# A change to a kernel

A Trainium2 kernel in raw Bass. Each change is traced through the code before it is run; then its result is given, and at the end why.

## The kernel

This version passes the check below. Lines that stand in the diff are not repeated here, as marked.

~~~python
import concourse.bass as bass
from concourse import mybir
from contextlib import ExitStack
def modulated_linear_then_gru(
    nc: bass.Bass,
    x_cm: bass.AP,
    cond_cm: bass.AP,
    w_mod_cm: bass.AP,
    w_in_cm: bass.AP,
    w_rec_cm: bass.AP,
    w_out_cm: bass.AP,
    gate_bias: bass.AP,
    out_bias: bass.AP,
    out: bass.AP,
):
    fp32 = mybir.dt.float32
    bf16 = mybir.dt.bfloat16
    ALU = mybir.AluOpType
    ACT = mybir.ActivationFunctionType
    P = 128
    KC = x_cm.shape[1]
# ... lines 22 to 31 stand in the diff
    ctx = ExitStack()
# ... lines 33 to 48 stand in the diff
        bias_hi = sb("bias_hi", [96, 3, C], bf16)
        bias_rest = sb("bias_rest", [96, 3, C])
# ... lines 51 to 190 stand in the diff
            def own(ins):
# ... lines 192 to 374 stand in the diff
    import concourse.bacc as bacc
    from concourse.bass_utils import run_bass_kernel_spmd
    def channel_major(a):
        return np.ascontiguousarray(np.asarray(a).T.reshape(-1, 128, a.shape[0]).transpose(1, 0, 2))
    x = np.asarray(inputs["x"])
    nb, nt, nch = x.shape
    w = {g: (inputs[f"L1_cond_Wx{g}"], inputs[f"L1_cond_Wh{g}"]) for g in "rzh"}
    bias = np.zeros((96, 3, nch), x.dtype)
    for i, g in enumerate("rzh"):
        for row in (0, 32, 64):
            bias[row, i] = inputs[f"L1_cond_bx{g}"]
            bias[row + 1, i] = inputs[f"L1_cond_bh{g}"]
    arrays = {
        "x_cm": channel_major(x.transpose(1, 0, 2).reshape(nt * nb, nch)),
        "cond_cm": channel_major(inputs["cond_1024"]),
        "w_mod_cm": channel_major(np.asarray(inputs["L0_cond_weight"]).T),
        "w_in_cm": np.ascontiguousarray(np.stack([channel_major(w[g][0]) for g in "rzh"], 1)),
        "w_rec_cm": np.ascontiguousarray(np.stack([channel_major(w[g][1]) for g in "rzh"], 1)),
        "w_out_cm": channel_major(inputs["L1_cond_Whq"]),
        "gate_bias": bias,
        "out_bias": np.ascontiguousarray(np.asarray(inputs["L1_cond_bhq"]).reshape(-1, 128).T),
# ... lines 396 to 402 stand in the diff
~~~

## The check

Each version is built for the chip and then run in the instruction-level simulator with its race detector on. The run must end, and the outputs must be finite and agree with the reference within bounds. A version can fail by a data race, a semaphore race, a deadlock, NaN or inf, wrong values, a read of memory that it has not written, or a refusal by the build. The simulator fills memory that was never written with NaN and refuses most reads of bytes that still belong to an earlier tile.

## Change 1, to the kernel above

~~~diff
--- before.py
+++ after.py
@@ -22,10 +22,14 @@
     C = P * KC
     B = cond_cm.shape[2]
     T = x_cm.shape[2] // B
-    HALF = 8
-    HC = HALF * B
-    BLOCK = 2 * HALF
-    ITERS = T // BLOCK
+    BLOCK = 16
+    BC = BLOCK * B
+    BODY = 2 * BLOCK
+    ITERS = T // BODY
+    NB = T // BLOCK
+    GROUPS = 4
+    GC = T * B // GROUPS
+    PARTS = 3
     R, Z, G = 0, 1, 2
     EPS = 1e-8
     SCALE = float(C) ** -0.5
@@ -33,16 +37,18 @@
     with ctx:
         def sb(name, shape, dt=fp32):
             return ctx.enter_context(nc.sbuf_tensor(name, shape, dt))
-        def pb(name, shape):
-            return ctx.enter_context(nc.psum_tensor(name, shape, fp32))
+        def pb(name):
+            return ctx.enter_context(nc.psum_tensor(name, [P, 512], fp32))
         def sem(name):
             return ctx.enter_context(nc.semaphore(name))
         x = sb("x", [P, KC, T * B])
-        x1 = sb("x1", [P, KC, T * B])
+        x1 = sb("x1", [P, KC, (1 + NB + 1) * BC])
         cond = sb("cond", [P, KC, B])
         w_mod = sb("w_mod", [P, KC, C])
         w_in = sb("w_in", [P, 3, KC, C])
         w_rec = sb("w_rec", [P, 3, KC, C])
+        w_rest = sb("w_rest", [P, 3, KC, C])
+        w_part = [sb(f"w_part{i}", [P, 3, KC, C], bf16) for i in range(PARTS)]
         w_out = sb("w_out", [P, KC, C])
         bq = sb("bq", [P, KC])
         bias = sb("bias", [96, 3, C])
@@ -51,140 +57,137 @@
         bias_mid = sb("bias_mid", [96, 3, C], bf16)
         bias_rest2 = sb("bias_rest2", [96, 3, C])
         bias_parts = sb("bias_parts", [96, 3, C], bf16)
-        ones = sb("ones", [96, HC], bf16)
+        ones = sb("ones", [96, BC], bf16)
         ys = sb("ys", [P, KC, B])
         ys_sq = sb("ys_sq", [P, KC, B])
         w_mod_sq = sb("w_mod_sq", [P, KC, C])
         d_sq = sb("d_sq", [P, KC, B])
         minus_half = sb("minus_half", [P, KC, B])
         d = sb("d", [P, KC, B])
-        xs = sb("xs", [P, 2, KC, HALF, B])
-        lin = sb("lin", [P, 2, KC, HALF, B])
-        hidden = sb("hidden", [P, KC, BLOCK, B, 2])
+        xs = sb("xs", [P, KC, T, B])
+        lin = sb("lin", [P, KC, T, B])
+        hidden = sb("hidden", [P, KC, BODY, PARTS, B, 2])
+        r_hidden = sb("r_hidden", [P, KC, PARTS, B])
         r_gate = sb("r_gate", [P, KC, B])
+        z_sum = sb("z_sum", [P, KC, B])
+        z_pre = sb("z_pre", [P, KC, B])
         z_gate = sb("z_gate", [P, KC, B])
-        r_hidden = sb("r_hidden", [P, KC, B])
         scan_mul = sb("scan_mul", [P, KC, B, 2])
         scan_add = sb("scan_add", [P, KC, B, 2])
-        result = sb("result", [P, KC, BLOCK * B])
-        chunk_bank = [[pb(f"chunk_bank{p}{k}", [P, 512]) for k in range(KC)] for p in range(2)]
-        z_bank = [pb(f"z_bank{p}", [P, 512]) for p in range(2)]
-        y_bank = pb("y_bank", [P, 512])
-        lin_bank = pb("lin_bank", [P, 512])
+        result = sb("result", [P, 2, KC, BC])
+        hidden_bf = hidden[:, :, :, :, :, :].rearrange("p k s g b two -> p k s (g b two)").bitcast(bf16)
+        r_hidden_bf = r_hidden[:, :, :, :].rearrange("p k g b -> p k (g b)").bitcast(bf16)
+        def h_parts(k, slot, lo, hi):
+            return hidden_bf[:, k, slot, 4 * B * lo + 3:4 * B * hi:4]
+        def rh_parts(k, lo, hi):
+            return r_hidden_bf[:, k, 2 * B * lo + 1:2 * B * hi:2]
+        chunk_bank = [[pb(f"chunk_bank{p}{k}") for k in range(KC)] for p in range(2)]
+        z_bank = [pb(f"z_bank{p}") for p in range(2)]
+        z_rec_bank = pb("z_rec_bank")
+        y_bank = pb("y_bank")
+        lin_bank = [chunk_bank[1], [z_bank[1], y_bank]]
         def pre(parity, gate, m, lo, hi):
             if gate == Z:
-                return z_bank[parity][:, m * HC + lo * B:m * HC + hi * B]
-            at = 0 if gate == R else HC
+                return z_bank[parity][:, m * BC + lo * B:m * BC + hi * B]
+            at = 0 if gate == R else BC
             return chunk_bank[parity][m][:, at + lo * B:at + hi * B]
         ld_cond, ld_wmod, ld_bias, ld_bq = sem("ld_cond"), sem("ld_wmod"), sem("ld_bias"), sem("ld_bq")
-        ld_x = [sem(f"ld_x{i}") for i in range(4)]
+        ld_x = [sem(f"ld_x{i}") for i in range(GROUPS)]
         ld_win, ld_wrec, ld_wout = sem("ld_win"), sem("ld_wrec"), sem("ld_wout")
         dve_step = sem("dve_step")
+        ys_ready = sem("ys_ready")
         wsq_ready = sem("wsq_ready")
         dsq_ready = sem("dsq_ready")
         d_sq_ready = sem("d_sq_ready")
         exponent_ready = sem("exponent_ready")
         d_ready = sem("d_ready")
         bias_ready = sem("bias_ready")
-        ys_ready = sem("ys_ready")
+        part_ready = sem("part_ready")
+        rest_ready = sem("rest_ready")
         xs_ready = sem("xs_ready")
         linp_ready = sem("linp_ready")
         lin_ready = sem("lin_ready")
         x1_ready = sem("x1_ready")
         y_ready = sem("y_ready")
         res_ready = sem("res_ready")
-        stored = sem("stored")
+        stored = [sem(f"stored{q}") for q in range(2)]
         pre_r = [sem(f"pre_r{k}") for k in range(KC)]
-        pre_z = sem("pre_z")
+        rec_z = sem("rec_z")
         pre_g = [sem(f"pre_g{k}") for k in range(KC)]
         r_ready = [sem(f"r_ready{k}") for k in range(KC)]
         z_ready = sem("z_ready")
         g_ready = [sem(f"g_ready{k}") for k in range(KC)]
         rh_ready = [sem(f"rh_ready{k}") for k in range(KC)]
+        rh_rest = sem("rh_rest")
+        rh_rest2 = sem("rh_rest2")
+        z_summed = sem("z_summed")
+        pre_z = sem("pre_z")
         gates_ready = sem("gates_ready")
         h_ready = [sem(f"h_ready{k}") for k in range(KC)]
+        h_rest = sem("h_rest")
+        h_rest2 = sem("h_rest2")
         block = ctx.enter_context(nc.Block())
         @block.sync
         def _(sp):
-            quarter = T * B // 4
             sp.dma_start(cond[:, :, :], cond_cm).then_inc(ld_cond, 16)
-            sp.dma_start(x[:, :, 0:quarter], x_cm[:, :, 0:quarter]).then_inc(ld_x[0], 16)
-            sp.dma_start(w_in[:, :, :, :], w_in_cm).then_inc(ld_win, 16)
-            for i in range(1, 4):
-                at = slice(i * quarter, (i + 1) * quarter)
+            for q in range(2):
+                sp.sem_inc(stored[q], 16)
+            sp.dma_start(x[:, :, 0:GC], x_cm[:, :, 0:GC]).then_inc(ld_x[0], 16)
+            sp.dma_start(w_rec[:, :, :, :], w_rec_cm).then_inc(ld_wrec, 16)
+            for i in range(1, GROUPS):
+                at = slice(i * GC, (i + 1) * GC)
                 sp.dma_start(x[:, :, at], x_cm[:, :, at]).then_inc(ld_x[i], 16)
-            sp.wait_ge(res_ready, KC)
-            sp.dma_start(out[:, :, 0:HC], result[:, :, HC:2 * HC]).then_inc(stored, 16)
-            with sp.Fori(1, ITERS) as it:
-                sp.wait_ge(res_ready, it * (2 * KC) + KC)
-                sp.dma_start(out[:, :, bass.ds(it * (2 * HC) - HC, 2 * HC)], result[:, :, :]).then_inc(stored, 16)
-            sp.wait_ge(res_ready, ITERS * 2 * KC)
-            sp.dma_start(out[:, :, T * B - HC:T * B], result[:, :, 0:HC]).then_inc(stored, 16)
-            sp.wait_ge(stored, 16 * (ITERS + 1))
+            sp.dma_start(w_out[:, :, :], w_out_cm).then_inc(ld_wout, 16)
+            def store(n, parity):
+                sp.wait_ge(res_ready, (n + 1) * KC)
+                sp.dma_start(out[:, :, bass.ds(n * BC, BC)], result[:, 1 - parity, :, :]
+                             ).then_inc(stored[1 - parity], 16)
+            with sp.Fori(0, ITERS) as it:
+                for p in range(2):
+                    store(it * 2 + p, p)
+            store(NB, 0)
+            sp.wait_ge(stored[0], 16 + 16 * ITERS)
+            sp.wait_ge(stored[1], 16 + 16 * (ITERS + 1))
         @block.gpsimd
         def _(pool):
-            def scale_x(n, parity):
-                cols = bass.ds(n * HC, HC)
-                for k in range(KC):
-                    mul = nc.gpsimd.tensor_tensor(
-                        xs[:, parity, k, :, :], x[:, k, cols].rearrange("p (t b) -> p t b", b=B),
-                        ys[:, k, :].unsqueeze(1).to_broadcast([P, HALF, B]), ALU.mult)
-                mul.then_inc(xs_ready, 1)
-            def add_x(n, parity):
-                cols = bass.ds(n * HC, HC)
-                for k in range(KC):
-                    add = nc.gpsimd.tensor_tensor(
-                        x1[:, k, cols].rearrange("p (t b) -> p t b", b=B), lin[:, parity, k, :, :],
-                        x[:, k, cols].rearrange("p (t b) -> p t b", b=B), ALU.add)
-                add.then_inc(x1_ready, 1)
             nc.gpsimd.memset(minus_half[:, :, :], -0.5).then_inc(exponent_ready, 1)
+            nc.gpsimd.memset(x1[:, :, 0:BC], 0.0)
+            nc.gpsimd.memset(x1[:, :, (1 + NB) * BC:], 0.0).then_inc(x1_ready, 1)
             pool.wait_ge(exponent_ready, 1)
-            pool.wait_ge(ys_ready, 1)
-            pool.wait_ge(ld_x[0], 16)
-            scale_x(0, 0)
-            scale_x(1, 1)
             pool.wait_ge(d_sq_ready, 1)
             nc.gpsimd.tensor_tensor(d[:, :, :], d_sq[:, :, :], minus_half[:, :, :], ALU.pow).then_inc(d_ready, 1)
-            for n in range(2):
-                pool.wait_ge(lin_ready, n + 1)
-                add_x(n, n)
-            pool.wait_ge(linp_ready, 1)
-            scale_x(2, 0)
-            for i in range(1, 4):
-                pool.wait_ge(ld_x[i], 16)
-            def block_steps(it, last):
-                for p in range(2):
-                    n = it * 2 + p
-                    if not (last and p == 1):
-                        pool.wait_ge(linp_ready, n + 2)
-                        scale_x(n + 3, (p + 1) % 2)
-                    pool.wait_ge(lin_ready, n + 3)
-                    add_x(n + 2, p)
-            with pool.Fori(0, ITERS - 2) as it:
-                block_steps(it, False)
-            block_steps(ITERS - 2, True)
+            for i in range(GROUPS):
+                pool.wait_ge(lin_ready, i + 1)
+                for k in range(KC):
+                    add = nc.gpsimd.tensor_tensor(
+                        x1[:, k, BC + i * GC:BC + (i + 1) * GC],
+                        lin[:, k, :, :].rearrange("p t b -> p (t b)")[:, i * GC:(i + 1) * GC],
+                        x[:, k, i * GC:(i + 1) * GC], ALU.add)
+                add.then_inc(x1_ready, 1)
         @block.scalar
         def _(act):
             act.dma_start(w_mod[:, :, :], w_mod_cm).then_inc(ld_wmod, 16)
             act.dma_start(bias[:, :, :], gate_bias).then_inc(ld_bias, 16)
-            act.dma_start(w_rec[:, :, :, :], w_rec_cm).then_inc(ld_wrec, 16)
-            act.dma_start(w_out[:, :, :], w_out_cm).then_inc(ld_wout, 16)
+            act.dma_start(w_in[:, :, :, :], w_in_cm).then_inc(ld_win, 16)
             act.dma_start(bq[:, :], out_bias).then_inc(ld_bq, 16)
-            def step(it, s):
-                t = it * BLOCK + s
-                p, j = s // HALF, s % HALF
-                for k in range(KC):
-                    act.wait_ge(pre_r[k], t + 1)
-                    nc.scalar.activation(r_gate[:, k, :], pre(p, R, k, j, j + 1), ACT.Sigmoid).then_inc(r_ready[k], 1)
-                act.wait_ge(pre_z, t + 1)
-                zp = z_bank[p][:, 0:KC * HC].rearrange("p (k c) -> p k c", k=KC)[:, :, j * B:(j + 1) * B]
-                nc.scalar.activation(z_gate[:, :, :], zp, ACT.Sigmoid).then_inc(z_ready, 1)
-                for k in range(KC):
-                    act.wait_ge(pre_g[k], t + 1)
-                    nc.scalar.activation(scan_add[:, k, :, 0], pre(p, G, k, j, j + 1), ACT.Tanh).then_inc(g_ready[k], 1)
+            act.wait_ge(ld_wrec, 16)
+            nc.scalar.activation(w_part[0][:, :, :, :], w_rec[:, :, :, :], ACT.Copy).then_inc(part_ready, 1)
+            act.wait_ge(rest_ready, 1)
+            nc.scalar.activation(w_part[1][:, :, :, :], w_rest[:, :, :, :], ACT.Copy).then_inc(part_ready, 1)
             with act.Fori(0, ITERS) as it:
-                for s in range(BLOCK):
-                    step(it, s)
+                for s in range(BODY):
+                    t = it * BODY + s
+                    p, j = s // BLOCK, s % BLOCK
+                    for k in range(KC):
+                        act.wait_ge(pre_r[k], t + 1)
+                        nc.scalar.activation(r_gate[:, k, :], pre(p, R, k, j, j + 1),
+                                             ACT.Sigmoid).then_inc(r_ready[k], 1)
+                    act.wait_ge(pre_z, t + 1)
+                    nc.scalar.activation(z_gate[:, :, :], z_pre[:, :, :], ACT.Sigmoid).then_inc(z_ready, 1)
+                    for k in range(KC):
+                        act.wait_ge(pre_g[k], t + 1)
+                        nc.scalar.activation(scan_add[:, k, :, 0], pre(p, G, k, j, j + 1),
+                                             ACT.Tanh).then_inc(g_ready[k], 1)
         @block.vector
         def _(dve):
             done = [0]
@@ -192,183 +195,241 @@
                 done[0] += 1
                 ins.then_inc(dve_step, 1)
                 dve.wait_ge(dve_step, done[0])
+            def h_word(slot, part, k=slice(0, KC)):
+                return hidden[:, k, slot, part, :, 1]
+            def split_h(slot, t1):
+                for k in range(KC):
+                    dve.wait_ge(h_ready[k], t1)
+                nc.vector.tensor_tensor(h_word(slot, 1), h_word(slot, 0), h_high(slot, 0), ALU.subtract
+                                        ).then_inc(h_rest, 1)
+                dve.wait_ge(h_rest, t1)
+                nc.vector.tensor_tensor(h_word(slot, 2), h_word(slot, 1), h_high(slot, 1), ALU.subtract
+                                        ).then_inc(h_rest2, 1)
+            def h_high(slot, part):
+                return hidden_bf[:, :, slot, 4 * B * part + 3:4 * B * (part + 1):4]
             dve.wait_ge(ld_cond, 16)
             own(nc.vector.tensor_scalar(ys[:, :, :], cond[:, :, :], SCALE, None, ALU.mult))
-            nc.vector.tensor_copy(ys[:, :, :], ys[:, :, :]).then_inc(ys_ready, 1)
-            dve.wait_ge(ys_ready, 1)
-            own(nc.vector.tensor_tensor(ys_sq[:, :, :], ys[:, :, :], ys[:, :, :], ALU.mult))
-            for k in range(KC):
-                nc.vector.tensor_copy(hidden[:, k, BLOCK - 1, :, 1], cond[:, k, :]).then_inc(h_ready[k], 1)
+            nc.vector.tensor_tensor(ys_sq[:, :, :], ys[:, :, :], ys[:, :, :], ALU.mult).then_inc(ys_ready, 1)
             dve.wait_ge(ld_wmod, 16)
             nc.vector.tensor_tensor(w_mod_sq[:, :, :], w_mod[:, :, :], w_mod[:, :, :], ALU.mult).then_inc(wsq_ready, 1)
+            def scale_x(i):
+                dve.wait_ge(ld_x[i], 16)
+                steps = slice(i * T // GROUPS, (i + 1) * T // GROUPS)
+                for k in range(KC):
+                    mul = nc.vector.tensor_tensor(
+                        xs[:, k, steps, :], x[:, k, i * GC:(i + 1) * GC].rearrange("p (t b) -> p t b", b=B),
+                        ys[:, k, :].unsqueeze(1).to_broadcast([P, T // GROUPS, B]), ALU.mult)
+                mul.then_inc(xs_ready, 1)
+            def modulate(i):
+                dve.wait_ge(linp_ready, i + 1)
+                steps = slice(i * T // GROUPS, (i + 1) * T // GROUPS)
+                for k in range(KC):
+                    mul = nc.vector.tensor_tensor(
+                        lin[:, k, steps, :], lin_bank[i % 2][k][:, :].rearrange("p (t b) -> p t b", b=B),
+                        d[:, k, :].unsqueeze(1).to_broadcast([P, T // GROUPS, B]), ALU.mult)
+                mul.then_inc(lin_ready, 1)
+            scale_x(0)
+            own(nc.vector.memset(hidden[:, :, :, :, :, :], 0.0))
+            for k in range(KC):
+                nc.vector.tensor_copy(h_word(BODY - 1, 0, k), cond[:, k, :]).then_inc(h_ready[k], 1)
+            dve.wait_ge(dsq_ready, 1)
+            nc.vector.tensor_scalar(d_sq[:, :, :], z_rec_bank[:, 0:KC * B].rearrange("p (k b) -> p k b", k=KC),
+                                    EPS, None, ALU.add).then_inc(d_sq_ready, 1)
+            split_h(BODY - 1, 1)
             nc.vector.memset(scan_mul[:, :, :, :], 0.0)
             own(nc.vector.memset(ones[:, :], 1.0))
-            dve.wait_ge(dsq_ready, 1)
-            sums = lin_bank[:, 0:KC * B].rearrange("p (k b) -> p k b", k=KC)
-            nc.vector.tensor_scalar(d_sq[:, :, :], sums, EPS, None, ALU.add).then_inc(d_sq_ready, 1)
-            dve.wait_ge(ld_bias, 16)
-            own(nc.vector.tensor_copy(bias_hi[:, :, :], bias[:, :, :]))
-            own(nc.vector.tensor_tensor(bias_rest[:, :, :], bias[:, :, :], bias_hi[:, :, :], ALU.subtract))
-            own(nc.vector.tensor_copy(bias_mid[:, :, :], bias_rest[:, :, :]))
-            own(nc.vector.tensor_tensor(bias_rest2[:, :, :], bias_rest[:, :, :], bias_mid[:, :, :], ALU.subtract))
-            nc.vector.tensor_copy(bias_parts[0:32, :, :], bias_hi[0:32, :, :])
-            nc.vector.tensor_copy(bias_parts[32:64, :, :], bias_mid[32:64, :, :])
-            nc.vector.tensor_copy(bias_parts[64:96, :, :], bias_rest2[64:96, :, :]).then_inc(bias_ready, 1)
-            def modulate(n, parity):
-                prod = lin_bank[:, 0:KC * HC].rearrange("p (k t b) -> p k t b", k=KC, b=B)
-                dve.wait_ge(linp_ready, n + 1)
-                for k in range(KC):
-                    mul = nc.vector.tensor_tensor(
-                        lin[:, parity, k, :, :], prod[:, k, :, :],
-                        d[:, k, :].unsqueeze(1).to_broadcast([P, HALF, B]), ALU.mult)
-                mul.then_inc(lin_ready, 1)
-            def finish(n, parity, k):
-                at = HC * (1 - parity)
+            for i in range(1, GROUPS):
+                scale_x(i)
+                if i == 1:
+                    dve.wait_ge(d_ready, 1)
+                modulate(i - 1)
+                if i == 1:
+                    dve.wait_ge(ld_bias, 16)
+                    own(nc.vector.tensor_copy(bias_hi[:, :, :], bias[:, :, :]))
+                    own(nc.vector.tensor_tensor(bias_rest[:, :, :], bias[:, :, :], bias_hi[:, :, :], ALU.subtract))
+                    own(nc.vector.tensor_copy(bias_mid[:, :, :], bias_rest[:, :, :]))
+                    own(nc.vector.tensor_tensor(bias_rest2[:, :, :], bias_rest[:, :, :], bias_mid[:, :, :],
+                                                ALU.subtract))
+                    nc.vector.tensor_copy(bias_parts[0:32, :, :], bias_hi[0:32, :, :])
+                    nc.vector.tensor_copy(bias_parts[32:64, :, :], bias_mid[32:64, :, :])
+                    nc.vector.tensor_copy(bias_parts[64:96, :, :], bias_rest2[64:96, :, :]).then_inc(bias_ready, 1)
+                if i == 2:
+                    dve.wait_ge(part_ready, 1)
+                    nc.vector.tensor_tensor(w_rest[:, :, :, :], w_rec[:, :, :, :], w_part[0][:, :, :, :],
+                                            ALU.subtract).then_inc(rest_ready, 1)
+            modulate(GROUPS - 1)
+            dve.wait_ge(part_ready, 2)
+            nc.vector.tensor_tensor(w_part[2][:, :, :, :], w_rest[:, :, :, :], w_part[1][:, :, :, :],
+                                    ALU.subtract).then_inc(rest_ready, 1)
+            dve.wait_ge(ld_bq, 16)
+            def finish(it, n, parity, k):
+                if k == 0:
+                    dve.wait_ge(stored[1 - parity], it * 16 + 16)
                 nc.vector.scalar_tensor_tensor(
-                    out=result[:, k, at:at + HC], in0=y_bank[:, k * HC:(k + 1) * HC], scalar=bq[:, k:k + 1],
-                    in1=x1[:, k, bass.ds(n * HC, HC)], op0=ALU.add, op1=ALU.add).then_inc(res_ready, 1)
-            dve.wait_ge(d_ready, 1)
-            for n in range(2):
-                modulate(n, n)
-            dve.wait_ge(ld_bq, 16)
-            def block_steps(it, first, last):
-                for s in range(BLOCK):
-                    t = it * BLOCK + s
-                    p, j = s // HALF, s % HALF
+                    out=result[:, 1 - parity, k, :], in0=y_bank[:, k * BC:(k + 1) * BC], scalar=bq[:, k:k + 1],
+                    in1=x1[:, k, bass.ds(n * BC, BC)], op0=ALU.add, op1=ALU.add).then_inc(res_ready, 1)
+            with dve.Fori(0, ITERS) as it:
+                for s in range(BODY):
+                    t = it * BODY + s
+                    p, j = s // BLOCK, s % BLOCK
                     n = it * 2 + p
-                    before = (s - 1) % BLOCK
+                    before = (s - 1) % BODY
                     for k in range(KC):
-                        dve.wait_ge(h_ready[k], t + 1)
                         dve.wait_ge(r_ready[k], t + 1)
-                        nc.vector.tensor_tensor(r_hidden[:, k, :], r_gate[:, k, :], hidden[:, k, before, :, 1],
+                        nc.vector.tensor_tensor(r_hidden[:, k, 0, :], r_gate[:, k, :], h_word(before, 0, k),
                                                 ALU.mult).then_inc(rh_ready[k], 1)
-                    if j == 3 and not (last):
-                        modulate(n + 2, p)
-                    if j in (4, 5) and not (first and p == 0):
-                        if j == 4:
-                            dve.wait_ge(y_ready, n)
-                            if p == 0:
-                                dve.wait_ge(stored, it * 16)
-                            elif first:
-                                pass
-                        finish(n - 1, 1 - p, j - 4)
+                    dve.wait_ge(rh_ready[1], t + 1)
+                    nc.vector.tensor_tensor(r_hidden[:, :, 1, :], r_hidden[:, :, 0, :],
+                                            r_hidden_bf[:, :, 1:2 * B:2], ALU.subtract).then_inc(rh_rest, 1)
+                    dve.wait_ge(rh_rest, t + 1)
+                    nc.vector.tensor_tensor(r_hidden[:, :, 2, :], r_hidden[:, :, 1, :],
+                                            r_hidden_bf[:, :, 2 * B + 1:4 * B:2], ALU.subtract).then_inc(rh_rest2, 1)
+                    dve.wait_ge(rec_z, t + 1)
+                    nc.vector.tensor_reduce(
+                        z_sum[:, :, :],
+                        z_rec_bank[:, 0:KC * PARTS * B].rearrange("p (m g b) -> p m b g", m=KC, g=PARTS),
+                        axis=mybir.AxisListType.X, op=ALU.add).then_inc(z_summed, 1)
+                    dve.wait_ge(z_summed, t + 1)
+                    nc.vector.tensor_tensor(
+                        z_pre[:, :, :], z_sum[:, :, :],
+                        z_bank[p][:, 0:KC * BC].rearrange("p (m c) -> p m c", m=KC)[:, :, j * B:(j + 1) * B],
+                        ALU.add).then_inc(pre_z, 1)
+                    if j in (8, 9):
+                        if j == 8:
+                            dve.wait_ge(y_ready, n + 1)
+                        finish(it, n, p, j - 8)
                     dve.wait_ge(z_ready, t + 1)
-                    nc.vector.tensor_tensor(scan_add[:, :, :, 1], z_gate[:, :, :], hidden[:, :, before, :, 1],
-                                            ALU.mult).then_inc(gates_ready, 1)
+                    nc.vector.tensor_tensor(scan_add[:, :, :, 1], z_gate[:, :, :], h_word(before, 0),
+                                            ALU.mult)
                     nc.vector.tensor_scalar(scan_mul[:, :, :, 1], z_gate[:, :, :], -1.0, 1.0, ALU.mult,
                                             ALU.add).then_inc(gates_ready, 1)
-                    dve.wait_ge(gates_ready, 2 * t + 2)
+                    dve.wait_ge(gates_ready, t + 1)
                     for k in range(KC):
                         dve.wait_ge(g_ready[k], t + 1)
                         nc.vector.tensor_tensor_scan(
-                            hidden[:, k, s, :, :].rearrange("p b two -> p (b two)"),
+                            hidden[:, k, s, 0, :, :].rearrange("p b two -> p (b two)"),
                             scan_mul[:, k, :, :].rearrange("p b two -> p (b two)"),
                             scan_add[:, k, :, :].rearrange("p b two -> p (b two)"),
                             0.0, ALU.mult, ALU.add).then_inc(h_ready[k], 1)
-            block_steps(0, True, False)
-            with dve.Fori(1, ITERS - 1) as it:
-                block_steps(it, False, False)
-            block_steps(ITERS - 1, False, True)
-            dve.wait_ge(y_ready, 2 * ITERS)
-            dve.wait_ge(stored, ITERS * 16)
+                    split_h(s, t + 2)
+            dve.wait_ge(y_ready, NB + 1)
             for k in range(KC):
-                finish(2 * ITERS - 1, 1, k)
+                finish(ITERS, NB, 0, k)
         @block.tensor
         def _(pe):
-            def product(bank_cols, w, m, moving, first, last=True):
-                for k in range(KC):
-                    mm = nc.tensor.matmul(bank_cols, w[:, k, m * P:(m + 1) * P], moving(k),
+            def product(cols, w, m, moving, first):
+                for k in range(KC):
+                    mm = nc.tensor.matmul(cols, w[:, k, m * P:(m + 1) * P], moving(k),
                                           start=(first and k == 0), stop=True, skip_group_check=True)
                 return mm
-            def mod_product(parity, m):
-                return product(lin_bank[:, m * HC:(m + 1) * HC], w_mod, m,
-                               lambda k: xs[:, parity, k, :, :].rearrange("p t b -> p (t b)"), m == 0)
-            def in_product(n, parity, gate, m):
-                cols = pre(parity, gate, m, 0, HALF)
-                first = (gate == R) or (gate == Z and m == 0)
-                product(cols, w_in[:, gate, :, :], m, lambda k: x1[:, k, bass.ds(n * HC, HC)], first)
-                return nc.tensor.matmul(cols, bias_parts[:, gate, m * P:(m + 1) * P], ones[:, :],
-                                        start=False, stop=True, skip_group_check=True)
-            def out_product(parity, m):
-                return product(y_bank[:, m * HC:(m + 1) * HC], w_out, m,
-                               lambda k: hidden[:, k, parity * HALF:(parity + 1) * HALF, :, 1]
-                               .rearrange("p t b -> p (t b)"), m == 0)
-            def rec_tile(parity, gate, m, k, j, moving):
-                return nc.tensor.matmul(pre(parity, gate, m, j, j + 1), w_rec[:, gate, k, m * P:(m + 1) * P], moving,
-                                        start=False, stop=True, skip_group_check=True)
+            def in_tile(n, parity, gate, m, k):
+                first = k == 0 and (gate == R or (gate == Z and m == 0))
+                return nc.tensor.matmul(pre(parity, gate, m, 0, BLOCK), w_in[:, gate, k, m * P:(m + 1) * P],
+                                        x1[:, k, bass.ds((n + 1) * BC, BC)],
+                                        start=first, stop=True, skip_group_check=True)
+            def in_bias(parity, gate, m):
+                return nc.tensor.matmul(pre(parity, gate, m, 0, BLOCK), bias_parts[:, gate, m * P:(m + 1) * P],
+                                        ones[:, :], start=False, stop=True, skip_group_check=True)
+            def out_tile(parity, m, k):
+                return nc.tensor.matmul(y_bank[:, m * BC:(m + 1) * BC], w_out[:, k, m * P:(m + 1) * P],
+                                        hidden[:, k, parity * BLOCK:(parity + 1) * BLOCK, 0, :, 1],
+                                        start=(m == 0 and k == 0), stop=True, skip_group_check=True)
+            def rec(cols, gate, m, k, wp, moving, first=False):
+                return nc.tensor.matmul(cols, w_part[wp][:, gate, k, m * P:(m + 1) * P], moving,
+                                        start=first, stop=True, skip_group_check=True)
+            pe.wait_ge(ys_ready, 1)
             pe.wait_ge(wsq_ready, 1)
             for m in range(KC):
-                mm = product(lin_bank[:, m * B:(m + 1) * B], w_mod_sq, m, lambda k: ys_sq[:, k, :], m == 0)
+                mm = product(z_rec_bank[:, m * B:(m + 1) * B], w_mod_sq, m, lambda k: ys_sq[:, k, :], m == 0)
             mm.then_inc(dsq_ready, 1)
-            pe.wait_ge(d_sq_ready, 1)
-            for n in range(2):
-                pe.wait_ge(xs_ready, n + 1)
-                if n:
-                    pe.wait_ge(lin_ready, n)
+            pe.wait_ge(ld_wmod, 16)
+            for i in range(GROUPS):
+                pe.wait_ge(xs_ready, i + 1)
+                if i >= 2:
+                    pe.wait_ge(lin_ready, i - 1)
                 for m in range(KC):
-                    mm = mod_product(n, m)
+                    mm = product(lin_bank[i % 2][m][:, :], w_mod, m,
+                                 lambda k: xs[:, k, i * T // GROUPS:(i + 1) * T // GROUPS, :]
+                                 .rearrange("p t b -> p (t b)"), True)
                 mm.then_inc(linp_ready, 1)
-            pe.wait_ge(ld_win, 16)
-            pe.wait_ge(bias_ready, 1)
-            pe.wait_ge(x1_ready, 1)
-            for gate in (R, Z, G):
-                for m in range(KC):
-                    in_product(0, 0, gate, m)
-            pe.wait_ge(ld_wrec, 16)
+                if i == 1:
+                    pe.wait_ge(ld_win, 16)
+                    pe.wait_ge(bias_ready, 1)
+                    pe.wait_ge(x1_ready, 2)
+                    for gate in (R, Z, G):
+                        for m in range(KC):
+                            for k in range(KC):
+                                in_tile(0, 0, gate, m, k)
+                            in_bias(0, gate, m)
+            pe.wait_ge(lin_ready, GROUPS)
+            pe.wait_ge(x1_ready, 1 + GROUPS)
+            pe.wait_ge(part_ready, 2)
+            pe.wait_ge(rest_ready, 2)
             pe.wait_ge(ld_wout, 16)
-            def block_steps(it, first, last):
-                for s in range(BLOCK):
-                    t = it * BLOCK + s
-                    p, j = s // HALF, s % HALF
+            OUT_AT = {1: (0, 0), 2: (0, 1), 3: (1, 0), 4: (1, 1)}
+            IN_AT = {j: c for j, c in zip((0, 5, 6, 7, 8, 9, 10, 11, 12, 13, 14, 15),
+                                          [(g, m, k) for g in (R, Z, G) for m in range(KC) for k in range(KC)])}
+            FIRST_PART = ((0, 0), (1, 0), (0, 1), (1, 1))
+            with pe.Fori(0, ITERS) as it:
+                for s in range(BODY):
+                    t = it * BODY + s
+                    p, j = s // BLOCK, s % BLOCK
                     n = it * 2 + p
-                    before = (s - 1) % BLOCK
-                    pe.wait_ge(h_ready[0], t + 1)
-                    rec_tile(p, R, 0, 0, j, hidden[:, 0, before, :, 1])
-                    if not (first and s == 0):
-                        pe.wait_ge(g_ready[1], t)
-                    rec_tile(p, R, 1, 0, j, hidden[:, 0, before, :, 1])
-                    pe.wait_ge(h_ready[1], t + 1)
-                    rec_tile(p, R, 0, 1, j, hidden[:, 1, before, :, 1]).then_inc(pre_r[0], 1)
-                    rec_tile(p, R, 1, 1, j, hidden[:, 1, before, :, 1]).then_inc(pre_r[1], 1)
-                    for k in range(KC):
-                        for m in range(KC):
-                            mm = rec_tile(p, Z, m, k, j, hidden[:, k, before, :, 1])
-                    mm.then_inc(pre_z, 1)
-                    pe.wait_ge(rh_ready[0], t + 1)
-                    rec_tile(p, G, 0, 0, j, r_hidden[:, 0, :])
-                    pe.wait_ge(r_ready[1], t + 1)
-                    rec_tile(p, G, 1, 0, j, r_hidden[:, 0, :])
-                    pe.wait_ge(rh_ready[1], t + 1)
-                    rec_tile(p, G, 0, 1, j, r_hidden[:, 1, :]).then_inc(pre_g[0], 1)
-                    rec_tile(p, G, 1, 1, j, r_hidden[:, 1, :]).then_inc(pre_g[1], 1)
-                    if j < 2:
-                        if not last:
-                            if j == 0:
-                                pe.wait_ge(xs_ready, n + 3)
-                                pe.wait_ge(lin_ready, n + 2)
-                            mm = mod_product(p, j)
-                            if j == 1:
-                                mm.then_inc(linp_ready, 1)
-                    elif not (last and p == 1):
-                        if j == 2:
-                            pe.wait_ge(x1_ready, n + 2)
-                        gate, m = ((R, 0), (R, 1), (Z, 0), (Z, 1), (G, 0), (G, 1))[j - 2]
-                        in_product(n + 1, 1 - p, gate, m)
-                    if j in (0, 1) and not (first and p == 0):
-                        if j == 0 and not (first and p == 1):
-                            pe.wait_ge(res_ready, KC * (n - 1))
-                        mm = out_product(1 - p, j)
-                        if j == 1:
+                    before = (s - 1) % BODY
+                    for k, m in FIRST_PART:
+                        if m == 0:
+                            pe.wait_ge(h_ready[k], t + 1)
+                        for wp in range(PARTS):
+                            rec(pre(p, R, m, j, j + 1), R, m, k, wp, h_parts(k, before, 0, 1))
+                    pe.wait_ge(h_rest, t + 1)
+                    for m in range(KC):
+                        for k in range(KC):
+                            for wp in range(2):
+                                rec(pre(p, R, m, j, j + 1), R, m, k, wp, h_parts(k, before, 1, 2))
+                    pe.wait_ge(h_rest2, t + 1)
+                    for m in range(KC):
+                        for k in range(KC):
+                            mm = rec(pre(p, R, m, j, j + 1), R, m, k, 0, h_parts(k, before, 2, 3))
+                        mm.then_inc(pre_r[m], 1)
+                    for m in range(KC):
+                        for k in range(KC):
+                            for wp in range(3):
+                                mm = rec(z_rec_bank[:, m * PARTS * B:(m + 1) * PARTS * B], Z, m, k, wp,
+                                         h_parts(k, before, 0, PARTS), m == 0 and k == 0 and wp == 0)
+                    mm.then_inc(rec_z, 1)
+                    for k, m in FIRST_PART:
+                        if m == 0:
+                            pe.wait_ge(rh_ready[k], t + 1)
+                        for wp in range(PARTS):
+                            rec(pre(p, G, m, j, j + 1), G, m, k, wp, rh_parts(k, 0, 1))
+                    pe.wait_ge(rh_rest, t + 1)
+                    for m in range(KC):
+                        for k in range(KC):
+                            for wp in range(2):
+                                rec(pre(p, G, m, j, j + 1), G, m, k, wp, rh_parts(k, 1, 2))
+                    pe.wait_ge(rh_rest2, t + 1)
+                    for m in range(KC):
+                        for k in range(KC):
+                            mm = rec(pre(p, G, m, j, j + 1), G, m, k, 0, rh_parts(k, 2, 3))
+                        mm.then_inc(pre_g[m], 1)
+                    if j in OUT_AT:
+                        m, k = OUT_AT[j]
+                        if m == 0 and k == 0 and p == 1:
+                            pe.wait_ge(res_ready, n * KC)
+                        mm = out_tile(1 - p, m, k)
+                        if m == KC - 1 and k == KC - 1:
                             mm.then_inc(y_ready, 1)
-            block_steps(0, True, False)
-            with pe.Fori(1, ITERS - 1) as it:
-                block_steps(it, False, False)
-            block_steps(ITERS - 1, False, True)
+                    if j in IN_AT:
+                        gate, m, k = IN_AT[j]
+                        in_tile(n + 1, 1 - p, gate, m, k)
+                        if k == KC - 1:
+                            in_bias(1 - p, gate, m)
             for k in range(KC):
                 pe.wait_ge(h_ready[k], T + 1)
-            pe.wait_ge(res_ready, KC * (2 * ITERS - 1))
+            pe.wait_ge(res_ready, KC * NB)
             for m in range(KC):
-                mm = out_product(1, m)
+                for k in range(KC):
+                    mm = out_tile(1, m, k)
             mm.then_inc(y_ready, 1)
 def kernel(**inputs):
     import numpy as np
@@ -396,7 +457,7 @@
     }
     nc = bacc.Bacc("TRN2", target_bir_lowering=False, num_devices=1)
     args = [nc.dram_tensor(k, a.shape, mybir.dt.from_np(a.dtype), kind="ExternalInput").ap() for k, a in arrays.items()]
-    out = nc.dram_tensor("out_cm", (128, nch // 128, nt * nb), mybir.dt.from_np(x.dtype), kind="ExternalOutput").ap()
+    out = nc.dram_tensor("out_cm", (128, nch // 128, (nt + 16) * nb), mybir.dt.from_np(x.dtype), kind="ExternalOutput").ap()
     modulated_linear_then_gru(nc, *args, out)
     got = run_bass_kernel_spmd(nc, [arrays], core_ids=[0]).results[0]["out_cm"]
-    return np.ascontiguousarray(got.reshape(128, nch // 128, nt, nb).transpose(3, 2, 1, 0).reshape(nb, nt, nch))
+    return np.ascontiguousarray(got[:, :, 16 * nb:].reshape(128, nch // 128, nt, nb).transpose(3, 2, 1, 0).reshape(nb, nt, nch))
~~~

### Trace

1. Hunks in order.
   - Constants: BLOCK=16, BODY=32, BC, GC, NB, PARTS=3.
   - Buffers: `x1` padded by two blocks; `w_rest`, `w_part`, wider `hidden`, `r_hidden`, `z_sum`, `z_pre`, whole-sequence `xs`/`lin`, two-slot `result`.
   - PSUM: `z_rec_bank` new, `lin_bank` an alias of chunk_bank[1], z_bank[1], y_bank.
   - Semaphores: `stored` doubled, plus `part_ready`, `rest_ready`, `rec_z`, `z_summed`, `h_rest`, `h_rest2`, `rh_rest`, `rh_rest2`.
   - SP: `sem_inc` on stored, NB+1 stores.
   - Pool: only the adds into x1. ACT: weight split, sigmoid from `z_pre`.
   - DVE: scaling, splitting, summing z. PE: bf16 part products.
   - Host: output 16 steps longer, first 16 dropped.

2. Shapes. `finish` uses j in (8,9) as k, and IN_AT zips 12 slots with 3·KC·KC, so KC=2. `lin_bank[...][:, :]` has 512 columns viewed with T/4 steps, so T·B=2048 is needed; the input sizes are not printed. With B=8, T=256: BC=128, NB=16, ITERS=8. R and G take 2·BC=256 columns; z_bank 256; z_rec_bank 48. PSUM banks: 4+2+1+1=8. SBUF: x, xs, lin 16 KiB each, x1 18 KiB, hidden 12 KiB, weights about 33 KiB; far below the limit.

3. Bit views. Word (g,b,1) has its high half at bf16 index 4(gB+b)+3. `4*B*lo+3:4*B*hi:4` picks B(hi-lo) of them. For r_hidden, `2*B*lo+1:2*B*hi:2` does the same. Truncation and two exact subtractions give three parts. The weight parts are bf16(w), bf16(rest) and the remainder. R and G take six leading products, Z all nine; the missing terms are near 2^-24. Values hold.

4. Setup cycle? PE squares wait on ys_ready and wsq_ready; DVE issues both first. dsq → d_sq → Pool → d_ready → modulate(0). PE i=1 waits for x1_ready≥2, that is the memset inc plus group 0's add, and bias_ready, which DVE gives in i=1 with no further PE need. DVE i=2 waits on part_ready 1 from ACT, whose only need is ld_wrec. rest_ready 1 → part_ready 2 → rest_ready 2. No cycle.

5. Bank reuse in setup. Group 2 overwrites chunk_bank[1] after lin_ready≥1; group 3 overwrites z_bank[1]/y_bank after lin_ready≥2. The in products of block 0 use parity 0, not aliased. PE waits for lin_ready 4 before the loop, which also follows DVE's read of z_rec_bank.

6. Loop counts. t=0: h_ready, h_rest and h_rest2 are 1 from `split_h(BODY-1, 1)`; PE waits for t+1=1. At step t DVE brings them to t+2. Middle t=100: PE needs 101, given at t=99. End: PE waits for T+1. gates_ready is now one per step and waited at t+1; the un-signalled scan_add write precedes it on the strict FIFO DVE queue.

7. Does PE write a chunk bank while ACT reads it? Sigmoid reads chunk_bank[p][0], then [1]. Meanwhile PE finishes R m=1 in the other bank and Z in z_rec_bank. G (k0,m0) waits for rh_ready[0]; every m=1 tile comes after rh_ready[1], thus after r_ready[1]. After tanh, the next R m=0 waits for h_ready[0], and m=1 follows h_ready[1], each implying g_ready. The Trainium skill's PSUM page makes same bank × quadrant overlap an error; this order closes it, though the old r_ready and g_ready waits are gone.

8. z path. rec_z t+1 precedes the reduce, z_summed precedes the add, pre_z precedes ACT. PE rewrites z_rec_bank at t+1 only after h_ready t+2, which DVE gives after its reduce. z_pre is rewritten after z_ready t+1 has been waited. z_bank[p] is read while PE fills z_bank[1-p]. The first Z matmul starts and clears the bank; m=1 columns then overwrite. Column order (m g b) matches the rearrange.

9. In products. R starts each chunk bank at j=0 (m=0) and j=6 (m=1), then G lands on clear bits. Z starts at j=8. At j=0 the other parity's last tanh is finished because h_ready t+1 has been waited. Last trip n+1=NB reads x1 from (NB+1)·BC, the zeroed tail.

10. y_bank. PE writes at j=1..4, y_ready n+1, DVE reads at j=8,9. For p=0 no res_ready wait precedes the write: is the previous read done? PE at j=1 waits for h_ready signalled by scans behind that `finish` in DVE order, so yes. Hidden slots of parity 1-p are overwritten a block later, after r_ready that follows the out products. Block 0 reads memset slots and cond, and its output is dropped.

11. Result slots. Block n uses slot 1-p. DVE waits for 16·it+16; sem_inc gives 16 and the it earlier stores 16 each. Trip 0: 16; trip 7: 128. Tail: stored[1] ≥ 144 = 16+8·16. SP ends on 144 and 160, matching 9 stores in slot 1. Only one store per semaphore is in flight. Yet the skill's DMA page says a DMA semaphore must be 0 at first DMA use, and here it holds 16. The increments stay ordered and exact, since the first store needs DVE's finish; whether a builder check objects is not shown.

12. Moved reads. DVE reads x1 in `finish` without waiting for x1_ready; PE waited for 5 before the loop, and r_ready carries it. r_hidden is rewritten after r_ready t+1, hence after G of t-1. w_rec reaches DVE through part_ready. `hidden` reads on DVE follow the h_ready waits in split_h.

13. Operands. bf16 weights meet bf16 moving data; fp32 meets fp32. `memset(hidden[:, :, :, :, :, :])` names five free dims over one contiguous run; it fits an instruction only once merged, and the merging is not printed. The other patterns have at most three free dims.

14. Weighing: no race, count error or unwritten read was found. Residual risks are the nonzero stored semaphore, the long memset pattern and the 512-column assumption. The riskiest new access is G's write into the bank ACT reads, closed by `pe.wait_ge(rh_ready[k], t + 1)` with FIRST_PART's order. A pass is expected.

Verdict before the run: it passes the check (chance of passing: 79 in 100).

### Result

The version passed the check.

## Why change 1 passed

A near version failed with a data race:

~~~text
RaceCondition: Single-core race (core 0)
WRITE(result) without proper synchronization with prior op READ(result) that updates stored to 16, but this WRITE only waited on stored >= 0. The prior op is SDMA packets on HWDGE queue of SP (qSPDynamicHW) engines 0,1,2,3,4,5,6,7,8,9,10,11,12,13,14,15 (#7 on engine 0).
Prior Instruction I-75 :  SP DMACopy out=[dt.float32@out_cm_set:R[SP_tmp_73][[2176, 256], [1, 1], [1, 128]], R64[SP_bcreg1_lo:SP_bcreg1_hi]] in=[dt.float32@result_set+256:[[512, 128], [128, 2], [1, 128]], R64[SP_bcreg1_lo:SP_bcreg1_hi]] queue=qSPDynamicHW mode=Copy oob_is_err=True cce_op=AluOpType.bypass single_packet=False ant_dge_precooked=False  update:S[stored]+=16
[cut]
~~~

From that version to this one:

~~~diff
--- before.py
+++ after.py
@@ -111,5 +111,5 @@
         y_ready = sem("y_ready")
         res_ready = sem("res_ready")
-        stored = sem("stored")
+        stored = [sem(f"stored{q}") for q in range(2)]
         pre_r = [sem(f"pre_r{k}") for k in range(KC)]
         rec_z = sem("rec_z")
@@ -131,4 +131,6 @@
         def _(sp):
             sp.dma_start(cond[:, :, :], cond_cm).then_inc(ld_cond, 16)
+            for q in range(2):
+                sp.sem_inc(stored[q], 16)
             sp.dma_start(x[:, :, 0:GC], x_cm[:, :, 0:GC]).then_inc(ld_x[0], 16)
             sp.dma_start(w_rec[:, :, :, :], w_rec_cm).then_inc(ld_wrec, 16)
@@ -139,10 +141,12 @@
             def store(n, parity):
                 sp.wait_ge(res_ready, (n + 1) * KC)
-                sp.dma_start(out[:, :, bass.ds(n * BC, BC)], result[:, 1 - parity, :, :]).then_inc(stored, 16)
+                sp.dma_start(out[:, :, bass.ds(n * BC, BC)], result[:, 1 - parity, :, :]
+                             ).then_inc(stored[1 - parity], 16)
             with sp.Fori(0, ITERS) as it:
                 for p in range(2):
                     store(it * 2 + p, p)
             store(NB, 0)
-            sp.wait_ge(stored, 16 * (NB + 1))
+            sp.wait_ge(stored[0], 16 + 16 * ITERS)
+            sp.wait_ge(stored[1], 16 + 16 * (ITERS + 1))
         @block.gpsimd
         def _(pool):
@@ -259,5 +263,7 @@
                                     ALU.subtract).then_inc(rest_ready, 1)
             dve.wait_ge(ld_bq, 16)
-            def finish(n, parity, k):
+            def finish(it, n, parity, k):
+                if k == 0:
+                    dve.wait_ge(stored[1 - parity], it * 16 + 16)
                 nc.vector.scalar_tensor_tensor(
                     out=result[:, 1 - parity, k, :], in0=y_bank[:, k * BC:(k + 1) * BC], scalar=bq[:, k:k + 1],
@@ -292,5 +298,5 @@
                         if j == 8:
                             dve.wait_ge(y_ready, n + 1)
-                        finish(n, p, j - 8)
+                        finish(it, n, p, j - 8)
                     dve.wait_ge(z_ready, t + 1)
                     nc.vector.tensor_tensor(scan_add[:, :, :, 1], z_gate[:, :, :], h_word(before, 0),
@@ -309,5 +315,5 @@
             dve.wait_ge(y_ready, NB + 1)
             for k in range(KC):
-                finish(NB, 0, k)
+                finish(ITERS, NB, 0, k)
         @block.tensor
         def _(pe):
~~~

The easiest place to break is reuse of `result`: DVE refills slot `1 - parity` while the SP store from two blocks earlier may still read it. Here `dve.wait_ge(stored[1 - parity], it * 16 + 16)` closes it. The initial `sp.sem_inc(stored[q], 16)` lets trip 0 pass. In trip 1, 32 requires slot 1's first store to be complete; in trip 7 the value is 128, and the tail write needs 144. One wait at k=0 covers both channel writes, since k=1 comes later in the same DVE stream.

The near version's `finish(n, parity, k)` had no such wait. Its message says the WRITE "only waited on stored >= 0" against a store reading `result_set+256`. With a row of 512 and a slot of 2·128 elements, 256 is the start of slot 1. The writing instruction is cut from the message; likely it is the DVE `scalar_tensor_tensor` in `finish`.

The message gives the deciding rule: a write must be synchronized with the DMA that read those bytes, here by a wait on its semaphore update. The Trainium skill's DMA page adds that one semaphore shared by DMAs in flight can pass early, which the split into `stored[0]` and `stored[1]` avoids. That page also asks for a DMA semaphore that is 0 at first DMA use. The check accepted 16, but a chip was not run.

The trace in hindsight. Step 11 decided it: slots, waits 16, 128 and 144, and final values 144 and 160 all recount correctly. Step 14 ranked the G write into the ACT-read bank as riskiest, while the near version's fault was in the result slots that step 11 had closed.

Step 1 is false in "Pool: only the adds into x1": the Pool hunk also adds two memsets of x1's padding, and Pool keeps the `minus_half` memset and the pow. Step 6 is false in one detail: `h_ready` becomes 1 from the two `tensor_copy` writes of `cond` into slot `BODY - 1`, and `split_h(BODY - 1, 1)` only waits on it and increments `h_rest` and `h_rest2`; the counts themselves are right.

Step 2 inferred the sizes from shapes; the message's 2176 = 2048 + 128 fits its T·B and BC. The pass settles for this check the doubts over the nonzero `stored` and the five-dimension memset, both open in steps 11 and 13.

To carry over. When a change adds double-buffered output slots stored by DMA, check that each refill waits on that slot's own completion count, and recount the first, last and tail trips including any initial credit.
